# A change to a kernel

A Trainium2 kernel in Tile. Each change is traced through the code before it is run; then its result is given, and at the end why.

## The inputs

The reference program's inputs, by name, type and shape:

~~~text
x: float32 [4, 512, 32, 32]
L0_conv_w_q: float32 [512, 512]
L0_conv_w_k: float32 [512, 512]
L0_conv_w_v: float32 [512, 512]
L0_conv_w_head: float32 [8, 8]
L0_conv_in_gamma: float32 [8]
L0_conv_in_beta: float32 [8]
L0_conv_w_proj: float32 [512, 512]
L0_conv_b_proj: float32 [512]
L1_conv_q_params: float32 [2, 9]
L1_conv_fc_w: float32 [512, 9]
L1_conv_fc_b: float32 [512]
L2_conv_Wq: float32 [512, 512]
L2_conv_bq: float32 [512]
L2_conv_Wkv: float32 [1024, 512]
L2_conv_bkv: float32 [1024]
L2_conv_Wp: float32 [512, 512]
L2_conv_bp: float32 [512]
L3_conv_mempool: float32 [2048, 512]
~~~

## The kernel

This version passes the check below. Parts that the changes do not touch are left out, as marked.

~~~python
import math
from contextlib import ExitStack
import concourse.bass as bass
import concourse.tile as tile
from concourse import mybir
from concourse.masks import make_identity
from concourse._compat import with_exitstack
F32 = mybir.dt.float32
AF = mybir.ActivationFunctionType
ALU = mybir.AluOpType
AX = mybir.AxisListType
PSUM = bass.MemoryType.PSUM
P = 128
B = 4
C = 512
T = 1024
KC = C // P
TC = T // P
NB = 512
NH = 8
HD = C // NH
GSZ = C // 32
QB = 2
NQ = 9
NL = 2
NI = 2048
IC = NI // P
TOPK = 8
# ... lines 29 to 36 stand in the diff
    nc = tc.nc
    out_v = out.rearrange("b (k p) h w -> b p k (h w)", p=P)
    x_v = a["x"].rearrange("b (k p) h w -> b p k (h w)", p=P)
    const = ctx.enter_context(tc.tile_pool(name="const", bufs=1))
    small = ctx.enter_context(tc.tile_pool(name="small", bufs=4))
    stage = ctx.enter_context(ExitStack())
# ... lines 43 to 49 stand in the diff
    def small_ps(name):
        return ps_s.tile([P, 2 * NB], F32, tag="sc", name=name)
    def chan(src, name):
        t = const.tile([P, KC], F32, tag=name, name=name)
        nc.scalar.dma_start(out=t, in_=src)
        return t
    whp = const.tile([P, NH], F32, tag="whp", name="whp")
# ... lines 57 to 60 left out
    gamma = const.tile([P, NH], F32, tag="gamma", name="gamma")
    nc.scalar.dma_start(out=gamma, in_=a["in_gamma"].partition_broadcast(P))
    beta = const.tile([P, NH], F32, tag="beta", name="beta")
# ... lines 64 to 69 left out
    fcw = const.tile([NQ, C], F32, tag="fcw", name="fcw")
    nc.scalar.dma_start(out=fcw, in_=a["fc_w"])
    qpar = const.tile([B, NL * NQ], F32, tag="qpar", name="qpar")
    nc.scalar.dma_start(out=qpar, in_=a["q_params"].partition_broadcast(B))
    ident = const.tile([P, P], F32, tag="ident", name="ident")
    make_identity(nc, ident)
    ones = const.tile([P, P], F32, tag="ones", name="ones")
    nc.gpsimd.memset(ones, 1.0)
    mhalf = const.tile([P, NH], F32, tag="mhalf", name="mhalf")
    nc.gpsimd.memset(mhalf, -0.5)
    gavg = const.tile([P, P], F32, tag="gavg", name="gavg")
    nc.gpsimd.memset(gavg, 1.0 / GSZ)
    gavg_v = gavg.rearrange("p (g i) -> p g i", i=GSZ)
    nc.gpsimd.affine_select(
        out=gavg_v, in_=gavg_v, compare_op=ALU.is_ge, fill=0.0, base=0,
        pattern=[[-GSZ, P // GSZ], [0, GSZ]], channel_multiplier=1,
    )
    nc.gpsimd.affine_select(
        out=gavg_v, in_=gavg_v, compare_op=ALU.is_ge, fill=0.0, base=GSZ - 1,
        pattern=[[GSZ, P // GSZ], [0, GSZ]], channel_multiplier=-1,
    )
    NQ16 = P // NH
    wmix = const.tile([P, NH, NQ16], F32, tag="wmix", name="wmix")
    nc.gpsimd.memset(wmix, SCALE)
    nc.gpsimd.affine_select(
        out=wmix, in_=wmix, compare_op=ALU.is_ge, fill=0.0, base=0,
        pattern=[[0, NH], [-NH, NQ16]], channel_multiplier=1,
    )
    nc.gpsimd.affine_select(
        out=wmix, in_=wmix, compare_op=ALU.is_ge, fill=0.0, base=NH - 1,
# ... lines 100 to 106 stand in the diff
        )
    def group_coeffs_parts(mean, var, tag):
        ps = small_ps(f"gps_{tag}")
# ... lines 110 to 125 left out
    def group_coeffs(mean, var, tag):
        parts = group_coeffs_parts(mean, var, tag)
        next(parts)
        return next(parts)
    def project(w, src, name, evacuate):
        for m in range(KC):
# ... lines 132 to 138 stand in the diff
                    ))
            evacuate(m, ps)
    def project_tokens(w, src, name, evacuate):
        for t in range(0, TC, 2):
# ... lines 143 to 149 stand in the diff
            evacuate(t, ps)
    ycols = const.tile([P, KC, B], F32, tag="ycols", name="ycols")
    l1 = {}
    dram = ctx.enter_context(tc.tile_pool(name="dram", bufs=1, space=bass.MemoryType.DRAM))
    x1 = [dram.tile([P, KC, T], F32, tag=f"x1_{b}", name=f"x1_{b}") for b in range(B)]
    x2 = [dram.tile([P, KC, T], F32, tag=f"x2_{b}", name=f"x2_{b}") for b in range(B)]
    TB = 2 * P
    UNITS = [(j, c) for j in range(TC) for c in range(T // TB)]
# ... lines 158 to 163 stand in the diff
            return w
        def prepare(b):
            I = img[b]
# ... lines 167 to 173 left out
            for k in range(KC):
                st = small.tile([P, 2, 6], F32, tag="bnst", name=f"st_a{b}_{k}")
                for i in range(2):
                    nc.vector.bn_stats(st[:, i, :], xn[:, k, i * NB:(i + 1) * NB])
                nc.vector.bn_aggr(mv[:, k, :], st.rearrange("p i s -> p (i s)"))
                yield
            parts = group_coeffs_parts(mv[:, :, 0], mv[:, :, 1], f"a{b}")
            next(parts)
            yield
            gm, rstd, dm = next(parts)
# ... lines 184 to 191 left out
        def take_q(b):
            I = img[b]
            q = I["q"] = apool.tile([P, KC, T], F32, tag="q", name=f"q0_{b}")
            project(I["w_q"], I["xn"], f"q0_{b}",
                    lambda m, ps: nc.scalar.copy(q[:, m, :], ps))
# ... lines 197 to 201 left out
        def take_v(b):
            I = img[b]
            v = I["v"] = apool.tile([P, TC, C], F32, tag="v", name=f"v0_{b}")
            wv0 = I["w_v"]
            project_tokens(wv0, I["xn"], f"v0_{b}",
                           lambda t, ps: nc.scalar.copy(v[:, t:t + 2, :], ps))
# ... lines 208 to 214 stand in the diff
            vsum = small.tile([P, KC, 2], F32, tag="vsum", name=f"vsum{b}")
            for half in range(2):
                for par in range(2):
                    nc.vector.tensor_scalar_mul(
                        vsum[half * HD:(half + 1) * HD, :, par],
                        vps[par * HD:(par + 1) * HD, 0:KC], float(T),
# ... lines 221 to 223 left out
        def scores(b, u):
# ... lines 225 to 228 left out
            s2 = apool.tile([P, NH, TB], F32, tag="s2", bufs=2, name=f"s2_{nm}")
            for i in range(2):
# ... lines 231 to 237 stand in the diff
                            start=True, stop=True,
# ... lines 239 to 247 stand in the diff
                        nc.sync.dma_start(out=s2[h::NH], in_=ss[:, r, 2 * i + m, :])
            img[b][u] = s2
        def mix(b, u):
            j, c = u
            I = img[b]
            s2 = I.pop(u)
            evs = []
            for t in range(TB // P):
                nm = f"{b}_{j}_{c * (TB // P) + t}"
                e = apool.tile([P, NH, NH, NQ16], F32, tag="e", bufs=4, name=f"e_{nm}")
# ... lines 258 to 271 stand in the diff
                I["es", j] = apool.tile([P, NH, P], F32, tag="es", bufs=2, name=f"es_{b}_{j}")
                I["es2", j] = apool.tile([P, NH, P], F32, tag="es2", bufs=2, name=f"es2_{b}_{j}")
            es, es2 = I["es", j], I["es2", j]
# ... lines 275 to 288 stand in the diff
            finish(b)
            if c == 0:
                I["pv", j] = ps_m.tile([P, KC, P], F32, tag="mm", name=f"pv_{b}_{j}")
            pv = I["pv", j]
            for t, ev in enumerate(I.pop(("e", u))):
                tt = c * (TB // P) + t
# ... lines 295 to 301 stand in the diff
                            skip_group_check=True,
                        ))
            if c == T // TB - 1:
                I["due"] = j
        def finish(b):
            I = img[b]
            j = I.pop("due", None)
# ... lines 309 to 311 left out
            if j == 0:
                I["o"] = apool.tile([P, KC, T], F32, tag="o", name=f"o0_{b}")
                I["st"] = small.tile([P, KC, TC], F32, tag="inst", bufs=2, name=f"inst_{b}")
            o, st = I["o"], I["st"]
            sm = apool.tile([P, 2, KC, P], F32, tag="sm", bufs=2, name=f"sm_{nm}")
# ... lines 317 to 352 stand in the diff
            red = small.tile([P, KC], F32, tag="red", name=f"red_{b}")
            nc.vector.tensor_reduce(red, I["st"], AX.X, ALU.add)
            ssq = small.tile([P, KC, 2], F32, tag="ssq", name=f"ssq_{b}")
            for half in range(2):
                for r in range(2):
                    nc.vector.tensor_copy(
                        ssq[half * HD:(half + 1) * HD, :, r], red[r * HD:(r + 1) * HD]
# ... lines 360 to 368 left out
            nc.vector.scalar_tensor_tensor(bb, al, -1.0 / T, beta, ALU.mult, ALU.add)
            nc.vector.tensor_mul(bb, bb, I["vsum"])
            for g in range(NH):
                og = o[:, :, g * P:(g + 1) * P]
                nc.vector.tensor_scalar(
                    og, og, al[:, g:g + 1], bb[:, g:g + 1], ALU.mult, ALU.add
                )
        def put_out(b):
            I = img[b]
            mv1 = const.tile([P, 2, KC], F32, tag=f"mv1_{b}", name=f"mv1_{b}")
            mv = small.tile([P, KC, 2], F32, tag="mv", name=f"mv_b{b}")
# ... lines 380 to 386 stand in the diff
                    )
                    nc.sync.dma_start(out=x1[b][:, m, n * NB:(n + 1) * NB], in_=xr)
                    nc.vector.bn_stats(st[:, n, :], xr)
                nc.vector.bn_aggr(mv[:, m, :], st.rearrange("p i s -> p (i s)"))
# ... lines 391 to 394 left out
        def gate_input(b):
            mv1 = l1[b]
            gm, rstd, dm = group_coeffs(mv1[:, 0, :], mv1[:, 1, :], f"b{b}")
            gc1 = const.tile([P, 2, KC], F32, tag=f"gc1_{b}", name=f"gc1_{b}")
# ... lines 399 to 402 left out
        for _ in prepare(0):
# ... lines 404 to 407 left out
        for b in range(B):
            ahead = prepare(b + 1) if b + 1 < B else iter(())
            for s, u in enumerate(UNITS):
# ... lines 411 to 424 left out
            apply(b, UNITS[-2])
            if b + 1 < B:
# ... lines 427 to 432 stand in the diff
            put_out(b)
        gate_input(B - 1)
    D = 1 << NQ
    TWO_PI = 2.0 * math.pi
    gate = const.tile([P, KC, B], F32, tag="gate", name="gate")
    with tc.tile_pool(name="circ", bufs=2) as cp:
# ... lines 439 to 441 left out
        nc.vector.tensor_scalar(ang[:, 1, :], qpar, 0.5, math.pi / 2, ALU.mult, ALU.add)
# ... lines 443 to 448 left out
        nc.vector.scalar_tensor_tensor(ang, turns, -hi, ang, ALU.mult, ALU.add)
        nc.vector.scalar_tensor_tensor(ang, turns, hi - TWO_PI, ang, ALU.mult, ALU.add)
# ... lines 451 to 455 left out
        for k in range(KC):
            nc.tensor.transpose(yps[0:B, k * P:(k + 1) * P], ycols[:, k, :], ident)
# ... lines 458 to 462 left out
        nc.vector.tensor_reduce(nrm, sq, AX.X, ALU.add)
# ... lines 464 to 467 left out
        for l in range(NL):
            for qb in range(NQ):
# ... lines 470 to 476 left out
                if qb == 0:
# ... lines 478 to 483 left out
                    nc.vector.scalar_tensor_tensor(
                        new_v[:, 1], old_v[:, 1], c_, ss_v[:, 0], ALU.mult, ALU.add
                    )
                else:
# ... lines 488 to 491 left out
                    for c in range(2):
# ... lines 493 to 496 left out
                        nc.vector.scalar_tensor_tensor(
                            new_v[:, :, c, 1 - c], old_v[:, :, c, 1], c_, ss_v[:, :, c, 0],
                            ALU.mult, ALU.add,
# ... lines 500 to 504 left out
        for w in range(NQ):
            nc.vector.tensor_reduce(
                pw[:, w, :],
                probs.rearrange("p (hi t lo) -> p t hi lo", t=2, lo=D >> (w + 1)),
                AX.XY, ALU.add,
# ... lines 510 to 513 left out
        nc.tensor.transpose(zps[0:NQ, 0:B], zs, ident[0:B, 0:B])
# ... lines 515 to 527 left out
    for b in range(B):
        mv1, gc1 = l1[b]
        s1 = const.tile([P, KC], F32, tag=f"s1_{b}", name=f"s1_{b}")
        t1 = const.tile([P, KC], F32, tag=f"t1_{b}", name=f"t1_{b}")
        nc.vector.tensor_mul(s1, gc1[:, 1, :], gate[:, :, b])
        nc.vector.tensor_mul(t1, gc1[:, 0, :], s1)
        nc.vector.tensor_scalar_mul(t1, t1, -1.0)
        nc.vector.tensor_scalar_add(s1, s1, 1.0)
        mv2 = const.tile([P, 2, KC], F32, tag=f"mv2_{b}", name=f"mv2_{b}")
        nc.vector.tensor_mul(mv2[:, 0, :], mv1[:, 0, :], s1)
        nc.vector.tensor_add(mv2[:, 0, :], mv2[:, 0, :], t1)
        nc.vector.tensor_mul(mv2[:, 1, :], mv1[:, 1, :], s1)
        nc.vector.tensor_mul(mv2[:, 1, :], mv2[:, 1, :], s1)
        l2[b] = (mv2, s1, t1)
# ... lines 542 to 544 left out
    ps_s = stage.enter_context(tc.tile_pool(name="ps_s2", bufs=3, space=PSUM))
    ps_m = stage.enter_context(tc.tile_pool(name="ps_m2", bufs=2, space=PSUM))
    UNITS = [(m, n, t) for m in range(KC) for n in range(T // NB) for t in range(0, TC, 2)]
    with ExitStack() as lctx:
        apool = lctx.enter_context(tc.tile_pool(name="attn2", bufs=1))
# ... lines 550 to 560 left out
        def prepare2(b):
            I = img[b]
            mv2, s1, t1 = l2[b]
# ... lines 564 to 567 left out
            parts = group_coeffs_parts(mv2[:, 0, :], mv2[:, 1, :], f"c{b}")
            next(parts)
            yield
            gm, rstd, _ = next(parts)
# ... lines 572 to 575 left out
            nc.vector.tensor_sub(ta, t1, gm)
            nc.vector.tensor_mul(ta, ta, rstd)
            tb = I["tb"] = small.tile([P, KC], F32, tag="tb", name=f"tb_{b}")
            nc.vector.tensor_add(tb, t1, bp2)
            for k in range(KC):
                nc.vector.tensor_scalar(
                    xn[:, k, :], xn[:, k, :], sa[:, k:k + 1], ta[:, k:k + 1],
                    ALU.mult, ALU.add,
                )
                yield
        def take_q2(b):
            q = img[b]["q"] = apool.tile([P, KC, T], F32, tag="q", name=f"q2_{b}")
            project(wts["Wq"], img[b]["xn"], f"q2_{b}", lambda m, ps: nc.vector.tensor_scalar(
                q[:, m, :], ps, bq2[:, m:m + 1], SCALE, ALU.add, ALU.mult))
# ... lines 590 to 593 left out
        def take_v2(b):
            v = img[b]["v"] = apool.tile([P, TC, C], F32, tag="v", name=f"v2_{b}")
            project_tokens(wts["Wv"], img[b]["xn"], f"v2_{b}", lambda t, ps: nc.vector.tensor_add(
                v[:, t:t + 2, :], ps, bv2.rearrange("p c -> p () c").to_broadcast([P, 2, C])))
        def scores2(b, u):
            m, n, t0 = u
            I = img[b]
            nm = f"c{b}_{m}_{n}"
            es = []
# ... lines 603 to 609 stand in the diff
                        start=True, stop=True,
                    ))
                e = apool.tile([P, 2, NB], F32, tag="e", bufs=6, name=f"e_{nm}_{t}")
                nc.scalar.activation(e, sc, AF.Exp)
# ... lines 614 to 622 left out
        def apply2(b, u):
# ... lines 624 to 626 left out
            if t0 == 0:
                I["pv", m, n] = mm_tile(f"pv_c{b}_{m}_{n}")
            pv = I["pv", m, n]
            for i, e in enumerate(I.pop(("e", u))):
# ... lines 631 to 637 stand in the diff
            if t0 == TC - 2:
                I["due"] = (m, n)
        def finish2(b):
            I = img[b]
            due = I.pop("due", None)
# ... lines 643 to 645 left out
            nm = f"c{b}_{m}_{n}"
            if due == (0, 0):
                I["o"] = apool.tile([P, KC, T], F32, tag="o", name=f"o2_{b}")
# ... lines 649 to 655 stand in the diff
            ri = apool.tile([P, NB], F32, tag="ri", bufs=2, name=f"ri_{nm}")
# ... lines 657 to 668 stand in the diff
            mv = small.tile([P, KC, 2], F32, tag="mv", name=f"mv_d{b}")
            def add_out(m, ps):
                st = small.tile([P, 2, 6], F32, tag="bnst", name=f"st_d{b}_{m}")
                for n in range(T // NB):
                    xr = apool.tile([P, NB], F32, tag="xr", bufs=4, name=f"xr_c{b}_{m}_{n}")
                    nc.sync.dma_start(out=xr, in_=x1[b][:, m, n * NB:(n + 1) * NB])
                    nc.scalar.activation(
                        xr, xr, AF.Identity, bias=I["tb"][:, m:m + 1], scale=s1[:, m:m + 1])
                    nc.vector.tensor_add(xr, ps[:, n * NB:(n + 1) * NB], xr)
                    nc.sync.dma_start(out=x2[b][:, m, n * NB:(n + 1) * NB], in_=xr)
                    nc.vector.bn_stats(st[:, n, :], xr)
                nc.vector.bn_aggr(mv[:, m, :], st.rearrange("p i s -> p (i s)"))
            project(wts["Wp"], I["o"], f"p2_{b}", add_out)
            gc3 = const.tile([P, 2, KC], F32, tag=f"gc3_{b}", name=f"gc3_{b}")
# ... lines 683 to 691 left out
        for _ in prepare2(0):
# ... lines 693 to 696 left out
        for b in range(B):
            ahead = prepare2(b + 1) if b + 1 < B else iter(())
            for s, u in enumerate(UNITS):
# ... lines 700 to 710 left out
                take_k2(b + 1)
            finish2(b)
            if b + 1 < B:
# ... lines 714 to 726 stand in the diff
    ps_t = stage.enter_context(tc.tile_pool(name="ps_t3", bufs=2, space=PSUM))
    with ExitStack() as lctx:
        mpool = lctx.enter_context(tc.tile_pool(name="mem", bufs=1))
        xn3 = [None] * B
        def prepare3(b):
            xn = xn3[b] = mpool.tile([P, KC, T], F32, tag="xn", bufs=2, name=f"xn_d{b}")
            gc3 = l3[b][1]
            for k in range(KC):
                nc.sync.dma_start(out=xn[:, k, :], in_=x2[b][:, k, :])
            for k in range(KC):
                nc.vector.tensor_scalar(
                    xn[:, k, :], xn[:, k, :], gc3[:, 0, k:k + 1], gc3[:, 1, k:k + 1],
                    ALU.subtract, ALU.mult,
                )
        def attention(b, tt):
            nm = f"{b}_{tt}"
            att = mpool.tile([P, NI], F32, tag="att", bufs=3, name=f"att_{nm}")
            for half in range(2):
                sc = ps_s.tile([P, T], F32, tag="sc", name=f"at_{nm}_{half}")
# ... lines 746 to 752 stand in the diff
                        ))
                nc.scalar.copy(att[:, half * T:(half + 1) * T], sc)
            return att
# ... lines 756 to 794 stand in the diff
        for k in range(KC):
            m_ = mpool.tile([P, NI], F32, tag=f"memT{k}", name=f"memT{k}")
# ... lines 797 to 813 stand in the diff
    out_v = out.rearrange("b (k p) h w -> b p k (h w)", p=P)
    x_v = a["x"].rearrange("b (k p) h w -> b p k (h w)", p=P)
    const = ctx.enter_context(tc.tile_pool(name="const", bufs=1))
    xpool = ctx.enter_context(tc.tile_pool(name="xpool", bufs=1))
    wpool = ctx.enter_context(tc.tile_pool(name="wpool", bufs=1))
    small = ctx.enter_context(tc.tile_pool(name="small", bufs=4))
    ps_s = ctx.enter_context(tc.tile_pool(name="ps_s", bufs=2, space=PSUM))
    ps_t = ctx.enter_context(tc.tile_pool(name="ps_t", bufs=2, space=PSUM))
    ps_m = ctx.enter_context(tc.tile_pool(name="ps_m", bufs=2, space=PSUM))
# ... lines 823 to 827 left out
    def load_w(slot, src, name):
        w = wpool.tile([P, KC, C], F32, tag=f"w{slot}", name=name)
        nc.sync.dma_start(out=w, in_=src)
# ... lines 831 to 836 left out
    def chan(src, name):
        t = const.tile([P, KC], F32, tag=name, name=name)
        nc.scalar.dma_start(out=t, in_=src)
        return t
    whx = const.tile([P, KC, NH], F32, tag="whx", name="whx")
    for half in range(2):
        nc.scalar.dma_start(
            out=whx[half * HD:(half + 1) * HD],
            in_=a["w_head"][half].partition_broadcast(HD),
        )
    gamma = const.tile([P, NH], F32, tag="gamma", name="gamma")
    nc.scalar.dma_start(out=gamma, in_=a["in_gamma"].partition_broadcast(P))
    beta = const.tile([P, NH], F32, tag="beta", name="beta")
# ... lines 850 to 855 left out
    fcw = const.tile([NQ, C], F32, tag="fcw", name="fcw")
    nc.scalar.dma_start(out=fcw, in_=a["fc_w"])
    qpar = const.tile([B, NL * NQ], F32, tag="qpar", name="qpar")
    nc.scalar.dma_start(out=qpar, in_=a["q_params"].partition_broadcast(B))
    bv2 = const.tile([P, C], F32, tag="bv2", name="bv2")
# ... lines 861 to 864 left out
    ident = const.tile([P, P], F32, tag="ident", name="ident")
    make_identity(nc, ident)
    ones = const.tile([P, P], F32, tag="ones", name="ones")
    nc.gpsimd.memset(ones, 1.0)
    mhalf = const.tile([P, NH], F32, tag="mhalf", name="mhalf")
    nc.gpsimd.memset(mhalf, -0.5)
    gavg = const.tile([P, P], F32, tag="gavg", name="gavg")
    nc.gpsimd.memset(gavg, 1.0 / GSZ)
    gavg_v = gavg.rearrange("p (g i) -> p g i", i=GSZ)
    nc.gpsimd.affine_select(
        out=gavg_v, in_=gavg_v, compare_op=ALU.is_ge, fill=0.0, base=0,
        pattern=[[-GSZ, P // GSZ], [0, GSZ]], channel_multiplier=1,
    )
    nc.gpsimd.affine_select(
        out=gavg_v, in_=gavg_v, compare_op=ALU.is_ge, fill=0.0, base=GSZ - 1,
# ... lines 880 to 882 left out
    def rsqrt(dst, src):
        nc.gpsimd.tensor_tensor(
            dst, src, mhalf[:dst.shape[0], :dst.shape[1]], ALU.pow
        )
    def channel_stats(b, tag):
        mv = small.tile([P, KC, 2], F32, tag="mv", name=f"mv_{tag}{b}")
        for k in range(KC):
            st = small.tile([P, 2, 6], F32, tag="bnst", name=f"st_{tag}{b}_{k}")
            for i in range(2):
                nc.vector.bn_stats(st[:, i, :], xs[b][:, k, i * NB:(i + 1) * NB])
            nc.vector.bn_aggr(mv[:, k, :], st.rearrange("p i s -> p (i s)"))
        return mv[:, :, 0], mv[:, :, 1]
    def group_coeffs(mean, var, tag):
        ps = mm_tile(f"gps_{tag}")
# ... lines 897 to 919 left out
    def project(w, src, name, evacuate):
        for m in range(KC):
            for n in range(T // NB):
                ps = mm_tile(f"{name}_{m}_{n}")
                for k in range(KC):
                    nc.tensor.matmul(
                        ps, w[:, k, m * P:(m + 1) * P], src[:, k, n * NB:(n + 1) * NB],
# ... lines 927 to 929 left out
    def project_tokens(w, src, name, evacuate):
        for t in range(TC):
            ps = mm_tile(f"{name}_{t}")
            for k in range(KC):
                nc.tensor.matmul(
                    ps, src[:, k, t * P:(t + 1) * P], w[:, k, :],
# ... lines 936 to 938 left out
    def softmax_rows(apool, sc, name):
        nmx = small.tile([P, 1], F32, tag="nmx", name=f"nmx_{name}")
        nc.vector.tensor_reduce(nmx, sc, AX.X, ALU.max, negate=True)
        pr = apool.tile([P, T], F32, tag="pr", bufs=3, name=f"pr_{name}")
        rs = small.tile([P, 1], F32, tag="rs", name=f"rs_{name}")
        nc.scalar.activation(pr, sc, AF.Exp, bias=nmx, scale=1.0, accum_out=rs)
        ri = small.tile([P, 1], F32, tag="ri", name=f"ri_{name}")
        nc.vector.reciprocal(ri, rs)
        nc.vector.tensor_scalar_mul(pr, pr, ri)
        return pr, rs, ri
    def transpose_probs(pr, pT, j, name):
        for h in range(T // NB):
            tp = ps_t.tile([P, NB // P, P], F32, tag="tp", name=f"tp_{name}_{h}")
            for c in range(NB // P):
                t = h * (NB // P) + c
                nc.tensor.transpose(tp[:, c, :], pr[:, t * P:(t + 1) * P], ident)
            dst = pT[:, h * (NB // P):(h + 1) * (NB // P), j * P:(j + 1) * P]
            if h == 0:
                nc.vector.tensor_copy(dst, tp)
            else:
                nc.scalar.copy(dst, tp)
    def values(v, pT, h, name):
        ps = mm_tile(f"pv_{name}")
        for t in range(TC):
            nc.tensor.matmul(
                ps[0:HD, 0:QB * P], v[:, t, h * HD:(h + 1) * HD], pT[:, t, :],
                start=(t == 0), stop=(t == TC - 1),
# ... lines 966 to 975 left out
    ycols = const.tile([P, KC, B], F32, tag="ycols", name="ycols")
    l1 = {}
    with ExitStack() as lctx:
        apool = lctx.enter_context(tc.tile_pool(name="attn0", bufs=1))
        for b in range(B):
# ... lines 981 to 987 left out
            v = apool.tile([P, TC, C], F32, tag="v", name=f"v0_{b}")
            project(wq0, xn, f"q0_{b}",
                    lambda m, n, ps: nc.scalar.copy(q[:, m, n * NB:(n + 1) * NB], ps))
            project(wk0, xn, f"k0_{b}",
                    lambda m, n, ps: nc.vector.tensor_copy(k_[:, m, n * NB:(n + 1) * NB], ps))
            project_tokens(wv0, xn, f"v0_{b}",
                           lambda t, ps: nc.scalar.copy(v[:, t, :], ps))
# ... lines 995 to 1002 left out
            for half in range(2):
                for par in range(2):
                    nc.vector.tensor_scalar_mul(
                        vsum[half * HD:(half + 1) * HD, :, par],
                        vps[par * HD:(par + 1) * HD, 0:KC], float(T),
# ... lines 1008 to 1010 left out
            st = {}
            def scores(u):
                g, qt = u
                nm = f"{b}_{g}_{qt}"
                if qt == 0:
                    st[g] = small.tile([P, 2, TC], F32, tag="inst", name=f"inst_{b}_{g}")
# ... lines 1017 to 1021 left out
                sc = ps_s.tile([P, T], F32, tag="sc", name=f"sc_{nm}")
                for n in range(T // NB):
                    for k in range(KC):
                        nc.tensor.matmul(
                            sc[:, n * NB:(n + 1) * NB], qg[:, k, :],
# ... lines 1027 to 1029 left out
                pr, rs, ri = softmax_rows(apool, sc, nm)
                nc.gpsimd.tensor_mul(st[g][:, 0, qt:qt + 1], rs, ri)
                junk = apool.tile([P, T], F32, tag="junk", name=f"junk_{nm}")
                nc.scalar.activation(
                    junk, pr, AF.Square, accum_out=st[g][:, 1, qt:qt + 1]
# ... lines 1035 to 1037 left out
            def attend(u, pr):
# ... lines 1039 to 1041 left out
                if j == 0:
                    blocks[0] = apool.tile(
                        [P, TC, QB * P], F32, tag="pT", bufs=2, name=f"pT_{nm}"
# ... lines 1045 to 1052 left out
                src = ps[0:HD, 0:QB * P].rearrange(
                    "p (i kc par) -> p par kc i", kc=KC, par=2
                )
                nc.vector.tensor_copy(o[0:HD, :, c0:c0 + w], src[:, 0])
                nc.scalar.copy(o[HD:P, :, c0:c0 + w], src[:, 1])
                if qt == TC - 1:
                    instance_norm(g)
            def instance_norm(g):
                nm = f"{b}_{g}"
                s = small.tile([P, 2], F32, tag="ins", name=f"ins_{nm}")
                nc.vector.tensor_reduce(s, st[g], AX.X, ALU.add)
# ... lines 1064 to 1107 left out
    with tc.tile_pool(name="circ", bufs=2) as cp:
# ... lines 1109 to 1197 left out
    for b in range(B):
        mv1, gc1 = l1[b]
        s1 = small.tile([P, KC], F32, tag="s1", name=f"s1_{b}")
        t1 = small.tile([P, KC], F32, tag="t1", name=f"t1_{b}")
# ... lines 1202 to 1217 left out
    with ExitStack() as lctx:
        apool = lctx.enter_context(tc.tile_pool(name="attn2", bufs=1))
        for b in range(B):
# ... lines 1221 to 1233 left out
            def scores(u):
# ... lines 1235 to 1237 left out
                sc = ps_s.tile([P, T], F32, tag="sc", name=f"sc_{nm}")
# ... lines 1239 to 1280 left out
    with ExitStack() as lctx:
        mpool = lctx.enter_context(tc.tile_pool(name="mem", bufs=1))
# ... lines 1283 to 1289 left out
        for b in range(B):
            xn = normalize(mpool, b, l3[b][:, 0, :], l3[b][:, 1, :], "d")
            def pick(tt):
                nm = f"{b}_{tt}"
                att = mpool.tile([P, NI], F32, tag="att", bufs=2, name=f"att_{nm}")
                for half in range(2):
                    sc = ps_s.tile([P, T], F32, tag="sc", name=f"at_{nm}_{half}")
# ... lines 1297 to 1305 left out
                top = small.tile([P, TOPK], F32, tag="top", name=f"top_{nm}")
# ... lines 1307 to 1309 left out
                nmx = small.tile([P, 1], F32, tag="nmx", name=f"tmx_{nm}")
                nc.vector.tensor_scalar_mul(nmx, top[:, 0:1], -1.0)
                et = small.tile([P, TOPK], F32, tag="et", name=f"et_{nm}")
                rs = small.tile([P, 1], F32, tag="rs", name=f"trs_{nm}")
                nc.scalar.activation(et, top, AF.Exp, bias=nmx, scale=1.0, accum_out=rs)
                ri = small.tile([P, 1], F32, tag="ri", name=f"tri_{nm}")
# ... lines 1316 to 1323 left out
            def read(tt, sp):
                nm = f"{b}_{tt}"
                j = tt % QB
                if j == 0:
                    blocks[0] = mpool.tile([P, IC, QB * P], F32, tag="spT", name=f"spT_{nm}")
                spT = blocks[0]
                for h in range(NI // NB):
                    tp = ps_t.tile([P, NB // P, P], F32, tag="tp", name=f"stp_{nm}_{h}")
                    for c in range(NB // P):
                        i = h * (NB // P) + c
                        nc.tensor.transpose(tp[:, c, :], sp[:, i * P:(i + 1) * P], ident)
                    dst = spT[:, h * (NB // P):(h + 1) * (NB // P), j * P:(j + 1) * P]
                    if h % 2 == 0:
                        nc.vector.tensor_copy(dst, tp)
                    else:
                        nc.scalar.copy(dst, tp)
                if j < QB - 1:
                    return
                t0 = (tt // QB) * QB * P
                for m in range(KC):
                    ps = mm_tile(f"rd_{nm}_{m}")
                    for i in range(IC):
                        nc.tensor.matmul(
                            ps[:, 0:QB * P], mem[:, i, m * P:(m + 1) * P], spT[:, i, :],
                            start=(i == 0), stop=(i == IC - 1),
                        )
                    xb = xs[b][:, m, t0:t0 + QB * P]
                    nc.vector.tensor_add(xb, ps[:, 0:QB * P], xb)
                nc.sync.dma_start(
                    out=out_v[b, :, :, t0:t0 + QB * P], in_=xs[b][:, :, t0:t0 + QB * P]
                )
            run_pipelined(range(TC), pick, read)
@with_exitstack
def net_kernel(ctx: ExitStack, tc: tile.TileContext, a: dict, out: bass.AP):
    with tc.tile_pool(name="keep", bufs=1) as keep:
        flag = keep.tile([1, 1], mybir.dt.int32, tag="flag", name="flag")
# ... lines 1360 to 1411 left out
~~~

## The check

Each version is built for the chip and then run in the instruction-level simulator with its race detector on. The run must end, and the outputs must be finite and agree with the reference within bounds. A version can fail by a data race, a semaphore race, a deadlock, NaN or inf, wrong values, a read of memory that it has not written, or a refusal by the build. The simulator fills memory that was never written with NaN and refuses most reads of bytes that still belong to an earlier tile. Tile gives a tile its slot at its first write; tiles of one tag take their slots in the order in which the code first writes them, while other ready work may be reordered; a deadlock over slots is found when the kernel is built.

## Change 1, to the kernel above

~~~diff
--- before.py
+++ after.py
@@ -29,8 +29,7 @@
 GN_EPS = 1e-5
 IN_EPS = 1e-5
 SCALE = HD ** -0.5
-R0_LO, R0_HI = 1e-18, 1e12
-R_LO, R_HI = 1e-30, 1e24
+R_LO, R_HI = 1e-18, 1e12
 TAKEN = -3.0e38
 @with_exitstack
 def fast_net(ctx: ExitStack, tc: tile.TileContext, a: dict, out: bass.AP, flag: bass.AP):
@@ -43,7 +42,7 @@
     ps_s = stage.enter_context(tc.tile_pool(name="ps_s", bufs=2, space=PSUM))
     ps_t = stage.enter_context(tc.tile_pool(name="ps_t", bufs=2, space=PSUM))
     ps_m = stage.enter_context(tc.tile_pool(name="ps_m", bufs=2, space=PSUM))
-    def pe(ins):
+    def pin(ins):
         return tc.keep_in_program_order(ins)
     def mm_tile(name):
         return ps_m.tile([P, NB], F32, tag="mm", name=name)
@@ -100,7 +99,7 @@
         pattern=[[0, NH], [NH, NQ16]], channel_multiplier=-1,
     )
     nc.vector.tensor_mul(wmix, wmix, whp.rearrange("p g -> p g ()").to_broadcast([P, NH, NQ16]))
-    counts = const.tile([P, 4 * B * TC], F32, tag="counts", name="counts")
+    seen = const.tile([P, NB], F32, tag="seen", name="seen")
     def rsqrt(dst, src):
         nc.gpsimd.tensor_tensor(
             dst, src, mhalf[:dst.shape[0], :dst.shape[1]], ALU.pow
@@ -132,7 +131,7 @@
             ps = ps_s.tile([P, T], F32, tag="sc", name=f"{name}_{m}")
             for n in range(T // NB):
                 for k in range(KC):
-                    pe(nc.tensor.matmul(
+                    pin(nc.tensor.matmul(
                         ps[:, n * NB:(n + 1) * NB],
                         w[:, k, m * P:(m + 1) * P], src[:, k, n * NB:(n + 1) * NB],
                         start=(k == 0), stop=(k == KC - 1),
@@ -143,7 +142,7 @@
             ps = ps_s.tile([P, 2, C], F32, tag="sc", name=f"{name}_{t}")
             for i in range(2):
                 for k in range(KC):
-                    pe(nc.tensor.matmul(
+                    pin(nc.tensor.matmul(
                         ps[:, i, :], src[:, k, (t + i) * P:(t + i + 1) * P], w[:, k, :],
                         start=(k == 0), stop=(k == KC - 1),
                     ))
@@ -158,6 +157,10 @@
     with ExitStack() as lctx:
         apool = lctx.enter_context(tc.tile_pool(name="attn0", bufs=1))
         img = [dict() for _ in range(B)]
+        waiting = []
+        def later(n):
+            for _ in range(min(n, len(waiting))):
+                waiting.pop(0)()
         def load_w0(key, name):
             w = apool.tile([P, KC, C], F32, tag="w", bufs=3, name=name)
             nc.sync.dma_start(out=w, in_=a[key])
@@ -208,7 +211,7 @@
             vps = mm_tile(f"vs_{b}")
             for m in range(KC):
                 for k in range(KC):
-                    pe(nc.tensor.matmul(
+                    pin(nc.tensor.matmul(
                         vps[:, m:m + 1], wv0[:, k, m * P:(m + 1) * P], I["ybar"][:, k:k + 1],
                         start=(k == 0), stop=(k == KC - 1),
                     ))
@@ -231,7 +234,7 @@
                 sc = ps_s.tile([P, 2, 2, TB], F32, tag="sc", name=f"sc_{nm}_{i}")
                 for m in range(2):
                     for r in range(2):
-                        pe(nc.tensor.matmul(
+                        pin(nc.tensor.matmul(
                             sc[:, r, m, :],
                             q[r * HD:(r + 1) * HD, 2 * i + m, j * P:(j + 1) * P],
                             k_[r * HD:(r + 1) * HD, 2 * i + m, c * TB:(c + 1) * TB],
@@ -239,9 +242,9 @@
                         ))
                 dst = ss[:, :, 2 * i:2 * i + 2, :]
                 if i == 0:
-                    nc.vector.tensor_copy(dst, sc)
+                    pin(nc.vector.tensor_copy(dst, sc))
                 else:
-                    nc.scalar.copy(dst, sc)
+                    pin(nc.scalar.copy(dst, sc))
                 for m in range(2):
                     for r in range(2):
                         h = r * KC + 2 * i + m
@@ -258,14 +261,14 @@
                 for half in range(2):
                     mx = ps_t.tile([P, NB // P, NH, NQ16], F32, tag="tp", name=f"mx_{nm}_{half}")
                     for i in range(NB // P):
-                        pe(nc.tensor.matmul(
+                        pin(nc.tensor.matmul(
                             mx[:, i], s2[:, half * (NB // P) + i, t * P:(t + 1) * P], wmix,
                             start=True, stop=True,
                         ))
-                    nc.scalar.activation(
+                    pin(nc.scalar.activation(
                         e[:, :, half * (NB // P):(half + 1) * (NB // P), :],
                         mx.rearrange("p i g q -> p g i q"), AF.Exp,
-                    )
+                    ))
                 evs.append(e.rearrange("p g i q -> p g (i q)"))
             I["e", u] = evs
             if c == 0:
@@ -275,14 +278,15 @@
             e2s = []
             for t, ev in enumerate(evs):
                 e2 = apool.tile([P, NH, P], F32, tag="e2", bufs=2, name=f"e2_{b}_{j}_{c}_{t}")
-                nc.scalar.activation(e2, ev, AF.Square)
+                pin(nc.scalar.activation(e2, ev, AF.Square))
                 e2s.append(e2)
+            later(1)
             for eng, s, parts in ((nc.vector, es, evs), (nc.gpsimd, es2, e2s)):
                 if c == 0:
-                    eng.tensor_add(s, parts[0], parts[1])
+                    pin(eng.tensor_add(s, parts[0], parts[1]))
                 else:
-                    eng.tensor_add(s, s, parts[0])
-                    eng.tensor_add(s, s, parts[1])
+                    pin(eng.tensor_add(s, s, parts[0]))
+                    pin(eng.tensor_add(s, s, parts[1]))
         def apply(b, u):
             j, c = u
             I = img[b]
@@ -295,7 +299,7 @@
                 for gp in range(KC):
                     for r in range(2):
                         g = 2 * gp + r
-                        pe(nc.tensor.matmul(
+                        pin(nc.tensor.matmul(
                             pv[r * HD:(r + 1) * HD, gp, :],
                             I["v"][:, tt, g * HD:(g + 1) * HD], ev[:, g, :],
                             start=(tt == 0 and gp == 0), stop=(tt == TC - 1),
@@ -317,36 +321,36 @@
             for i, src in enumerate((I.pop(("es", j)), I.pop(("es2", j)))):
                 ps = ps_t.tile([P, KC, P], F32, tag="tp", name=f"sum_{nm}_{i}")
                 for r in range(2):
-                    pe(nc.tensor.matmul(
+                    pin(nc.tensor.matmul(
                         ps[r * HD:(r + 1) * HD], ones[:, 0:HD],
                         src.rearrange("p (gp r) q -> p r gp q", r=2)[:, r],
                         start=True, stop=True,
                     ))
-                nc.scalar.copy(sm[:, i], ps)
+                pin(nc.scalar.copy(sm[:, i], ps))
             ri = sm[:, 0]
-            nc.vector.reciprocal(ri, ri)
             pv = I.pop(("pv", j))
-            for r in range(2):
-                src = pv[r * HD:(r + 1) * HD].rearrange(
-                    "p gp (kc par q) -> p par gp kc q", kc=KC, par=2)
-                rv = ri[r * HD:(r + 1) * HD].rearrange(
-                    "p gp (kc par q) -> p par gp kc q", kc=KC, par=2)
-                for par in range(2):
-                    dst = o[par * HD:(par + 1) * HD].rearrange(
-                        "p kc (gp r i) -> p r gp kc i", r=2, i=P
-                    )[:, r, :, :, j * NQ16:(j + 1) * NQ16]
-                    nc.vector.tensor_mul(dst, src[:, par], rv[:, par])
-            i = b * TC + j
-            w = apool.tile([P, KC, P], F32, tag="t1", bufs=2, name=f"seen_{nm}")
-            for n, (bound, op) in enumerate(((R0_LO, ALU.is_ge), (R0_HI, ALU.is_le))):
-                nc.vector.tensor_scalar(
-                    w, ri, bound, None, op, ALU.add,
-                    accum_out=counts[:, 2 * i + n:2 * i + n + 1],
-                )
             t1 = apool.tile([P, KC, P], F32, tag="t1", bufs=2, name=f"t1_{nm}")
-            nc.gpsimd.tensor_mul(t1, sm[:, 1], ri)
-            nc.gpsimd.tensor_mul(t1, t1, ri)
-            nc.vector.tensor_reduce(st[:, :, j], t1, AX.X, ALU.add)
+            def invert():
+                pin(nc.vector.reciprocal(ri, ri))
+                for r in range(2):
+                    i = 2 * (b * TC + j) + r
+                    nc.sync.dma_start(out=seen[i:i + 1, :], in_=ri[r * HD:r * HD + 1])
+                pin(nc.gpsimd.tensor_mul(t1, sm[:, 1], ri))
+                pin(nc.gpsimd.tensor_mul(t1, t1, ri))
+            def scale():
+                for r in range(2):
+                    src = pv[r * HD:(r + 1) * HD].rearrange(
+                        "p gp (kc par q) -> p par gp kc q", kc=KC, par=2)
+                    rv = ri[r * HD:(r + 1) * HD].rearrange(
+                        "p gp (kc par q) -> p par gp kc q", kc=KC, par=2)
+                    for par in range(2):
+                        dst = o[par * HD:(par + 1) * HD].rearrange(
+                            "p kc (gp r i) -> p r gp kc i", r=2, i=P
+                        )[:, r, :, :, j * NQ16:(j + 1) * NQ16]
+                        pin(nc.vector.tensor_mul(dst, src[:, par], rv[:, par]))
+            def square_sums():
+                pin(nc.vector.tensor_reduce(st[:, :, j], t1, AX.X, ALU.add))
+            waiting.extend((invert, scale, square_sums))
         def instance_norm(b):
             I = img[b]
             o = I["o"]
@@ -380,7 +384,7 @@
             def add_out(m, ps):
                 st = small.tile([P, 2, 6], F32, tag="bnst", name=f"st_b{b}_{m}")
                 for n in range(T // NB):
-                    xr = apool.tile([P, NB], F32, tag="xr", bufs=4, name=f"xr_{b}_{m}_{n}")
+                    xr = apool.tile([P, NB], F32, tag="xr", bufs=3, name=f"xr_{b}_{m}_{n}")
                     nc.sync.dma_start(out=xr, in_=x_v[b, :, m, n * NB:(n + 1) * NB])
                     nc.vector.scalar_tensor_tensor(
                         xr, ps[:, n * NB:(n + 1) * NB], bproj[:, m:m + 1], xr, ALU.add, ALU.add
@@ -427,6 +431,7 @@
                 take_k(b + 1)
             apply(b, UNITS[-1])
             finish(b)
+            later(len(waiting))
             instance_norm(b)
             if b + 1 < B:
                 take_v(b + 1)
@@ -603,7 +608,7 @@
             for t in range(t0, t0 + 2):
                 sc = ps_s.tile([P, 2, NB], F32, tag="sc", name=f"sc_{nm}_{t}")
                 for r in range(2):
-                    pe(nc.tensor.matmul(
+                    pin(nc.tensor.matmul(
                         sc[:, r, :],
                         I["k"][r * HD:(r + 1) * HD, m, t * P:(t + 1) * P],
                         I["q"][r * HD:(r + 1) * HD, m, n * NB:(n + 1) * NB],
@@ -631,7 +636,7 @@
                 t = t0 + i
                 for r in range(2):
                     h = 2 * m + r
-                    pe(nc.tensor.matmul(
+                    pin(nc.tensor.matmul(
                         pv[r * HD:(r + 1) * HD, :], I["v"][:, t, h * HD:(h + 1) * HD],
                         e[:, r, :], start=(t == 0), stop=(t == TC - 1),
                     ))
@@ -649,7 +654,7 @@
             es, pv = I.pop(("es", m, n)), I.pop(("pv", m, n))
             rsp = ps_s.tile([P, 2, NB], F32, tag="sc", name=f"rs_{nm}")[:, 0, :]
             for r in range(2):
-                pe(nc.tensor.matmul(
+                pin(nc.tensor.matmul(
                     rsp[r * HD:(r + 1) * HD, :], ones[:, 0:HD], es[:, r, :],
                     start=True, stop=True,
                 ))
@@ -657,12 +662,9 @@
             nc.scalar.copy(ri, rsp)
             nc.vector.reciprocal(ri, ri)
             nc.vector.tensor_mul(I["o"][:, m, n * NB:(n + 1) * NB], pv, ri)
-            i = 2 * B * TC + 2 * ((b * KC + m) * (T // NB) + n)
-            seen = apool.tile([P, NB], F32, tag="seen", bufs=2, name=f"seen_{nm}")
-            for w, (bound, op) in enumerate(((R_LO, ALU.is_ge), (R_HI, ALU.is_le))):
-                nc.vector.tensor_scalar(
-                    seen, ri, bound, None, op, ALU.add, accum_out=counts[:, i + w:i + w + 1]
-                )
+            for r in range(2):
+                i = 2 * (B * TC + (b * KC + m) * (T // NB) + n) + r
+                nc.sync.dma_start(out=seen[i:i + 1, :], in_=ri[r * HD:r * HD + 1])
         def put_out2(b):
             I = img[b]
             s1 = l2[b][1]
@@ -714,13 +716,17 @@
                 take_v2(b + 1)
             put_out2(b)
         norm3(B - 1)
+    counts = small.tile([P, 2], F32, tag="counts", name="counts")
+    passed = small.tile([P, NB], F32, tag="passed", bufs=1, name="passed")
+    for i, (bound, op) in enumerate(((R_LO, ALU.is_ge), (R_HI, ALU.is_le))):
+        nc.vector.tensor_scalar(
+            passed, seen, bound, None, op, ALU.add, accum_out=counts[:, i:i + 1]
+        )
     tot = small.tile([P, 1], F32, tag="tot", name="tot")
     nc.vector.tensor_reduce(tot, counts, AX.X, ALU.add)
     tps = mm_tile("tot")
     nc.tensor.matmul(tps[:, 0:1], ones, tot, start=True, stop=True)
-    nc.vector.tensor_scalar(
-        flag, tps[0:1, 0:1], float(P * NB * 4 * B * TC), None, ALU.not_equal
-    )
+    nc.vector.tensor_scalar(flag, tps[0:1, 0:1], float(2 * P * NB), None, ALU.not_equal)
     stage.close()
     stage = ctx.enter_context(ExitStack())
     ps_s = stage.enter_context(tc.tile_pool(name="ps_s3", bufs=3, space=PSUM))
@@ -746,7 +752,7 @@
                 for n in range(T // NB):
                     i0 = half * T + n * NB
                     for k in range(KC):
-                        pe(nc.tensor.matmul(
+                        pin(nc.tensor.matmul(
                             sc[:, n * NB:(n + 1) * NB],
                             xn3[b][:, k, tt * P:(tt + 1) * P], memT[k][:, i0:i0 + NB],
                             start=(k == 0), stop=(k == KC - 1),
@@ -756,39 +762,42 @@
         def pick(b, tt, att):
             nm = f"{b}_{tt}"
             top = small.tile([P, TOPK], F32, tag="top", name=f"top_{nm}")
-            nc.vector.max(top, att)
+            pin(nc.vector.max(top, att))
             ix = small.tile([P, TOPK], mybir.dt.uint32, tag="ix", name=f"ix_{nm}")
-            nc.vector.max_index(ix, top, att)
+            pin(nc.vector.max_index(ix, top, att))
             got = mpool.tile([P, TOPK, C], F32, tag="got", bufs=3, name=f"got_{nm}")
             for i in range(TOPK):
-                nc.gpsimd.indirect_dma_start(
+                pin(nc.gpsimd.indirect_dma_start(
                     out=got[:, i, :], out_offset=None, in_=a["mem"],
                     in_offset=bass.IndirectOffsetOnAxis(ap=ix[:, i:i + 1], axis=0),
-                )
+                ))
             nmx = small.tile([P, 1], F32, tag="nmx", name=f"tmx_{nm}")
-            nc.vector.tensor_scalar_mul(nmx, top[:, 0:1], -1.0)
+            pin(nc.vector.tensor_scalar_mul(nmx, top[:, 0:1], -1.0))
             et = small.tile([P, TOPK], F32, tag="et", name=f"et_{nm}")
             rs = small.tile([P, 1], F32, tag="rs", name=f"trs_{nm}")
             nc.scalar.activation(et, top, AF.Exp, bias=nmx, scale=1.0, accum_out=rs)
-            ri = small.tile([P, 1], F32, tag="ri", name=f"tri_{nm}")
-            nc.vector.reciprocal(ri, rs)
-            nc.vector.tensor_scalar_mul(et, et, ri)
             xr = mpool.tile([P, KC, P], F32, tag="xr", bufs=4, name=f"xr_d{nm}")
             nc.sync.dma_start(out=xr, in_=x2[b][:, :, tt * P:(tt + 1) * P])
-            return got, et, xr
+            return got, et, rs, xr
         def read(b, tt, picked):
-            got, et, xr = picked
+            got, et, rs, xr = picked
             nm = f"{b}_{tt}"
+            ri = small.tile([P, 1], F32, tag="ri", name=f"tri_{nm}")
+            pin(nc.vector.reciprocal(ri, rs))
+            pin(nc.vector.tensor_scalar_mul(et, et, ri))
             acc = mpool.tile([P, C], F32, tag="acc", bufs=2, name=f"acc_{nm}")
-            nc.vector.tensor_scalar_mul(acc, got[:, 0, :], et[:, 0:1])
+            pin(nc.vector.tensor_scalar_mul(acc, got[:, 0, :], et[:, 0:1]))
             for i in range(1, TOPK):
-                nc.vector.scalar_tensor_tensor(
+                pin(nc.vector.scalar_tensor_tensor(
                     acc, got[:, i, :], et[:, i:i + 1], acc, ALU.mult, ALU.add
-                )
+                ))
             tp = ps_t.tile([P, KC, P], F32, tag="tp", name=f"stp_{nm}")
             for m in range(KC):
-                pe(nc.tensor.transpose(tp[:, m, :], acc[:, m * P:(m + 1) * P], ident))
-            nc.vector.tensor_add(xr, tp, xr)
+                pin(nc.tensor.transpose(tp[:, m, :], acc[:, m * P:(m + 1) * P], ident))
+            return tp, xr
+        def put(b, tt, done):
+            tp, xr = done
+            pin(nc.vector.tensor_add(xr, tp, xr))
             nc.sync.dma_start(out=out_v[b, :, :, tt * P:(tt + 1) * P], in_=xr)
         prepare3(0)
         memT = []
@@ -797,17 +806,19 @@
             nc.sync.dma_start(out=m_, in_=a["memT"][k * P:(k + 1) * P, :])
             memT.append(m_)
         tiles = [(b, tt) for b in range(B) for tt in range(TC)]
-        atts, picks = {}, {}
-        for s in range(len(tiles) + 2):
+        atts, picks, sums = {}, {}, {}
+        for s in range(len(tiles) + 3):
             if s < len(tiles):
                 b, tt = tiles[s]
-                if tt == 2 and b + 1 < B:
-                    prepare3(b + 1)
                 atts[s] = attention(b, tt)
             if 0 <= s - 1 < len(tiles):
                 picks[s - 1] = pick(*tiles[s - 1], atts.pop(s - 1))
-            if s >= 2:
-                read(*tiles[s - 2], picks.pop(s - 2))
+            if s >= 3:
+                put(*tiles[s - 3], sums.pop(s - 3))
+            if 0 <= s - 2 < len(tiles):
+                sums[s - 2] = read(*tiles[s - 2], picks.pop(s - 2))
+            if s < len(tiles) and tt == 2 and b + 1 < B:
+                prepare3(b + 1)
 @with_exitstack
 def general_net(ctx: ExitStack, tc: tile.TileContext, a: dict, out: bass.AP):
     nc = tc.nc
~~~

### Trace

1. The hunks, in order.
   - Constants: R0_* removed, and R_LO and R_HI are now 1e-18 and 1e12.
   - `pe` becomes `pin`. `counts` in const becomes `seen` [128,512] F32.
   - Matmuls in the projections are renamed. A list `waiting` and `later(n)` are added.
   - Vps and scores: copies from PSUM tag sc to `ss` are pinned.
   - Mix: Exp, Square and the adds are pinned, and `later(1)` sits between the squares and the adds.
   - Finish: three closures (`invert`, `scale`, `square_sums`) are deferred. They touch tags sm, t1 and mm. Two row DMAs go into `seen`.
   - Put_out: tag xr goes from 4 to 3 buffers. `later(len(waiting))` is added before `instance_norm`.
   - Layer 2: two row DMAs replace the accumulating counts, and tag seen leaves attn2.
   - Flag: `counts` [128,2] and `passed` [128,512] in small, with target 2*P*NB.
   - Memory stage: operations pinned, reciprocal moved to `read`, new `put`, loop of 35 steps, `prepare3` moved to the end of a step.

2. Does every row of `seen` get written before it is read? Layer 0 uses `i = 2 * (b * TC + j) + r`. The first trip (b=0, j=0) gives rows 0 and 1, a middle trip (2, 3) gives 38 and 39, and the last (3, 7) gives 62 and 63. Layer 2 uses `2 * (B * TC + (b * KC + m) * (T // NB) + n) + r`: the first gives 64 and 65, and the last, b=3 m=3 n=1, gives 2*(32+31)+1 = 127. So 128 distinct rows are filled, all before the `tensor_scalar` over `seen`. No row is NaN.

3. Are the DMA shapes legal? `ri[r*HD:r*HD+1]` in layer 0 is [1,4,128] and the destination is [1,512]. Both hold 512 elements, contiguous in one partition (`sm[:, 0]` is the first 2048 bytes of a 4096-byte tile). The passing `dma_start(out=s2[h::NH], in_=ss[:, r, 2 * i + m, :])` pairs [16,8,256] with [128,256], so equal element count with unequal rank is accepted. Both sides are SBUF, which a DMA may touch, and no later dim steps a partition.

4. Does one row per half stand for all? The sums come from `ones[:, 0:HD]` as stationary operand, so all 64 output partitions of a half hold the same column sums. Row 0 or 64 carries the full information. The count per partition is 512+512 = 1024, and over 128 partitions 131072 = 2*128*512, exact in fp32. The target matches.

5. Could the narrower layer-2 bounds give wrong output? They only affect `flag`. A value outside would raise the flag, which by its name and the `general_net` beside it selects the other path; the selecting lines are left out. Inverses of sums of 1024 exponentials of scaled scores lie far inside 1e-18 to 1e12 for normalised data.

6. Closure capture: `ri`, `pv`, `t1`, `sm`, `o`, `st`, `j`, `b` are locals of one `finish` call, so each call has its own cells. `invert` and `scale` assign their own `i` and `src`. The outer `src` loop has ended and is not used by them. No late binding mixes two blocks.

7. Does holding pv longer exhaust tag mm (2 slots)? `finish(b)` at `apply(j+1, 0)` queues the three closures, then pv(j+1) is allocated. Both slots are taken until `scale`. T//TB = 4, so four mixes lie between consecutive c=0 applies. The first runs invert, the second scale, the third square_sums. Thus pv(j) is released before pv(j+2) is first written, whichever order mix and apply have inside a step. For j=6 then 7, pv(6) and pv(7) use two slots, and the last `finish` allocates no mm tile.

8. Does another mm tile come in between? In layer 0 the printed one is `vs_{b}` in `take_v(b + 1)`, called after `later(len(waiting))` and `instance_norm(b)`. `small_ps`, `project` and `project_tokens` use ps_s. Lines 411 to 424 are left out and are not guessed at. The printed users leave no cycle.

9. Tags sm and t1, two buffers each: in steady state block j is finished by its third mix, before finish of j+1. At the image end at most blocks 6 and 7 are both open, which is two. `later(len(waiting))` evaluates the length first and drains everything. `instance_norm` therefore reads a full `st` (8 columns) and a full `o`.

10. Order inside the deferred work: reciprocal writes `ri`, then DMAs, GpSimd and VectorE read it, and nothing rewrites it before the slot is released. These are tile accesses, so waits follow from the recorded accesses, the DMA's included. `t1` is in SBUF, so GpSimd never touches PSUM. The multiplication in `scale` takes one input from PSUM (`pv`) and one from SBUF, within the one-PSUM-input rule of the Trainium skill's "PSUM — Partial Sum Buffer".

11. Can pinning create a cycle? Pinned work is meant to follow code order on its engine. A cycle would need an earlier first write waiting for a slot whose last reader comes later in code. In scores and mix, e2's two slots are read by the adds right after `later(1)`, and the invoked closures need only sm, t1, pv and o. e's four slots hold two units' worth: a pair goes in mix and is read in `apply`. That distance is unchanged by the diff. No such cycle appears.

12. Memory stage. Step s=0 does attention 0. s=1 does attention 1 and pick 0. s=2 adds read 0, and s=3 does put 0, then read 1. At s=31, attention 31, pick 30, put 28, read 29. At s=34, put 31. `sums[s-3]` was set at step s-1, so each pop finds its key. Slots: xr holds tiles s-1, s-2, s-3, three of four. got holds two of three. tp(s-3) is read by `put` before tp(s-2) is written. rs and et live one step, two of four buffers.

13. `prepare3(b + 1)` at the end of the step with tt=2 of image b takes the xn slot of image b-1, whose last reader was attention(b-1, 7). The first use is attention(b+1, 0), five steps later. `s < len(tiles)` guards the stale `tt`. The x2 DMAs are earlier in code.

14. `read` reads `rs` and scales `et` in place before `acc` uses it. The same values as before result, so weights stay normalised.

15. Space: const grows by 2048-512 = 1536 bytes, small by 2048 plus four small slots for `counts`, and attn0's xr shrinks by 2048. The space in use during attn0 grows about 1.6 KiB net. Its full total cannot be formed, since k, xn and `ss` are declared in left-out lines; the visible tiles are large, so this stays open as a risk. Attn2 loses 4096 bytes.

16. Forecast. No certain fault was met. The riskiest new access is the read of pv(j) in `scale`, delayed past the allocation of pv(j+1). It is closed by `later(1)` in each of four mixes per j and by `later(len(waiting))` before `instance_norm`. The residue is attn0 space and the unseen loop body. The version is expected to pass.

Verdict before the run: it passes the check (chance of passing: 82 in 100).

### Result

The version passed the check. It also gave the right result on a Trainium2 chip.

## Why change 1 passed

A near version read memory that it had not written, or went out of bounds:

~~~text
RuntimeError: Attempt to read data for sbuf tensor inst_0_762 (id: 87) accessed memory that's partially uninitialized
~~~

From that version to this one:

~~~diff
--- before.py
+++ after.py
@@ -432,5 +432,5 @@
             apply(b, UNITS[-1])
             finish(b)
-            later(3)
+            later(len(waiting))
             instance_norm(b)
             if b + 1 < B:
~~~

The closest place to break is the end of an image. `square_sums` is now deferred, and it writes `st[:, :, j]`, one of eight columns of tag inst. `instance_norm` reads all eight with `nc.vector.tensor_reduce(red, I["st"], AX.X, ALU.add)`. The final `finish(b)` queues three closures for j=7. The three for j=6 were queued in `apply` of (7, 0) and are drained only one per mix.

The loop order is left out. `e` has four slots, two per unit, so units 28 and 29 are likely mixed before that `apply`. Mixes 30 and 31 then remain and run `invert` and `scale`. That leaves one closure of j=6 plus three of j=7, four in all.

`later(3)` would run `square_sums` of j=6 and `invert` and `scale` of j=7, leaving column 7 unwritten. The near version's message fits: `inst_0_762` is "partially uninitialized", and `inst_0` is the name of `I["st"]` for image 0. The two versions differ only in that call. `later(len(waiting))` takes the length at the call and empties the list before `instance_norm(b)`.

The rule is the checker's, from its description and the message: for a read such as this `tensor_reduce`, the tile's bytes must be written before they are read. Tile orders accesses that exist, and a closure not yet called has issued none.

The trace in hindsight. The forecast was right. Step 9 decided it: two blocks can be open at the image end, and the drain gives "a full `st` (8 columns)". It did not count the backlog.

Step 16, "in each of four mixes per j", is false at the end: j=7 gets none, and j=6 likely two.

Step 13, "five steps later", is false: from tt=2 to the next image's tile 0 is six steps (s=2 to s=8).

Step 11, "need only sm, t1, pv and o", is false: `invert` also writes `seen`, and `square_sums` writes `st`.

Steps 7, 8 and 15 lean on left-out lines. The pass settles the open doubts about attn0 space, mm slots and pinned order.

To carry over. When work that writes parts of a tile is deferred into a queue drained a fixed number at a time, count the backlog at the last block, not only in steady state, and check that it is empty before the code that reads the whole tile.
